# Widening the edge-weight ring and the scatter index table to all 128 partitions, with padded lanes for the scatter into the weight table

A Trainium2 kernel in raw Bass, reviewed for correctness before it was run.

## The reference

~~~python
import numpy as np
import jax
import jax.numpy as jnp
def _softmax(x, axis=-1):
    return jax.nn.softmax(x, axis=axis)
def _gelu(x):
    return jax.nn.gelu(x, approximate=True)
def _silu(x):
    return jax.nn.silu(x)
def _sigmoid(x):
    return jax.nn.sigmoid(x)
def _layernorm(x, axis=-1, eps=1e-05):
    m = jnp.mean(x, axis=axis, keepdims=True)
    v = jnp.var(x, axis=axis, keepdims=True)
    return (x - m) / jnp.sqrt(v + eps)
def _scatter_add(tgt, idx, src, axis=0):
    return tgt.at[idx].add(src)
def _segment_sum(src, seg, n):
    return jax.ops.segment_sum(src, seg, n)
kernel_name = 'mk_gps_d1_gnn_r8_13bfae'
def setup_inputs(seed: int=0):
    np.random.seed(seed)
    _w = jnp.asarray
    def _rec_inputs():
        import jax
        import jax.numpy as jnp
        _gk = jax.random.key(seed)
        x = -8.776e-05 + 1 * jax.random.normal(jax.random.fold_in(_gk, 1), (1250, 512), jnp.float32)
        _s = jax.random.randint(jax.random.fold_in(_gk, 2), (20000,), 0, 1250, jnp.int32)
        _d = jax.random.randint(jax.random.fold_in(_gk, 3), (20000,), 0, 1250, jnp.int32)
        _loop = jnp.arange(1250, dtype=jnp.int32)
        src = jnp.concatenate([_s, _d, _loop])
        dst = jnp.concatenate([_d, _s, _loop])
        _o = jnp.argsort(dst, stable=True)
        src = src[_o]
        dst = dst[_o]
        edge_attr_8 = jax.random.uniform(jax.random.fold_in(_gk, 11), (41250, 8), jnp.float32, 0.0, 0.999999)
        return (x, src, dst, edge_attr_8)
    x, src, dst, edge_attr_8 = _rec_inputs()
    def _L0_gnn_setup():
        import jax, jax.numpy as jnp
        import numpy as np
        N, E, D, H = (1250, 20000, 512, 8)
        HD = D // H
        SCALE = HD ** (-0.5)
        def _layernorm(x, g, b):
            mu = jnp.mean(x, axis=-1, keepdims=True)
            var = jnp.mean(jnp.square(x - mu), axis=-1, keepdims=True)
            return (x - mu) * jax.lax.rsqrt(var + 1e-05) * g + b
        key = jax.random.key(seed)
        ks = jax.random.split(key, 12)
        s = D ** (-0.5)
        return {'x': jax.random.normal(ks[0], (N, D), jnp.float32), 'edge_index': jax.random.randint(ks[1], (2, E), 0, N, jnp.int64), 'edge_weights': jax.random.uniform(ks[2], (E, H), jnp.float32), 'ln_g': jnp.ones((D,), jnp.float32), 'ln_b': jnp.zeros((D,), jnp.float32), 'Wq': jax.random.normal(ks[3], (D, D), jnp.float32) * s, 'bq': jnp.zeros((D,), jnp.float32), 'Wk': jax.random.normal(ks[4], (D, D), jnp.float32) * s, 'bk': jnp.zeros((D,), jnp.float32), 'Wv': jax.random.normal(ks[5], (D, D), jnp.float32) * s, 'bv': jnp.zeros((D,), jnp.float32), 'W1': jax.random.normal(ks[6], (D, D), jnp.float32) * s, 'b1': jnp.zeros((D,), jnp.float32), 'W2': jax.random.normal(ks[7], (D, D), jnp.float32) * s, 'b2': jnp.zeros((D,), jnp.float32)}
    _L0_gnn_all = _L0_gnn_setup()
    _L0_gnn_in = {k: v for k, v in _L0_gnn_all.items() if k in ('ln_g', 'ln_b', 'Wq', 'bq', 'Wk', 'bk', 'Wv', 'bv', 'W1', 'b1', 'W2', 'b2')}
    del _L0_gnn_all
    def _L0_mix_setup():
        import jax, jax.numpy as jnp
        import numpy as np
        B, S, DM = (4, 1024, 512)
        H = 8
        D = DM // H
        def _feature_map(t):
            return jax.nn.elu(t) + 1.0
        key = jax.random.key(seed)
        ks = jax.random.split(key, 9)
        s = 1.0 / np.sqrt(DM)
        x = jax.random.normal(ks[0], (B, S, DM), dtype=jnp.float32)
        Wq = jax.random.normal(ks[1], (DM, DM), dtype=jnp.float32) * s
        bq = jnp.zeros((DM,), dtype=jnp.float32)
        Wk = jax.random.normal(ks[2], (DM, DM), dtype=jnp.float32) * s
        bk = jnp.zeros((DM,), dtype=jnp.float32)
        Wv = jax.random.normal(ks[3], (DM, DM), dtype=jnp.float32) * s
        bv = jnp.zeros((DM,), dtype=jnp.float32)
        Wp = jax.random.normal(ks[4], (DM, DM), dtype=jnp.float32) * s
        bp = jnp.zeros((DM,), dtype=jnp.float32)
        return {'x': x, 'Wq': Wq, 'bq': bq, 'Wk': Wk, 'bk': bk, 'Wv': Wv, 'bv': bv, 'Wp': Wp, 'bp': bp}
    _L0_mix_all = _L0_mix_setup()
    _L0_mix_in = {k: v for k, v in _L0_mix_all.items() if k in ('Wq', 'bq', 'Wk', 'bk', 'Wv', 'bv', 'Wp', 'bp')}
    del _L0_mix_all
    def _L0_ffn_setup():
        import jax, jax.numpy as jnp
        import numpy as np
        MARK_AX = 0
        OPCODE_BASE = 16
        OP_SHL = OPCODE_BASE + 23
        OP_SHR = OPCODE_BASE + 24
        ALU_LO = 64
        ALU_HI = 80
        AX_CARRY_LO = 96
        OUTPUT_LO = 128
        OUTPUT_HI = 144
        B, SEQ, D = (8, 4096, 512)
        key = jax.random.key(seed)
        ks = jax.random.split(key, 6)
        x = jax.random.uniform(ks[0], (B, SEQ, D), dtype=jnp.float32) * 0.4
        mark = (jax.random.uniform(ks[1], (B, SEQ)) < 0.75).astype(jnp.float32)
        op_sel = jax.random.randint(ks[2], (B, SEQ), 0, 3)
        lo = jax.random.randint(ks[3], (B, SEQ), 0, 16)
        hi = jax.random.randint(ks[4], (B, SEQ), 0, 16)
        sa = jax.random.randint(ks[5], (B, SEQ), 0, 16)
        oh = lambda idx: jax.nn.one_hot(idx, 16, dtype=jnp.float32)
        x = x.at[..., MARK_AX].set(mark)
        x = x.at[..., OP_SHL].set((op_sel == 1).astype(jnp.float32))
        x = x.at[..., OP_SHR].set((op_sel == 2).astype(jnp.float32))
        x = x.at[..., ALU_LO:ALU_LO + 16].set(oh(lo))
        x = x.at[..., ALU_HI:ALU_HI + 16].set(oh(hi))
        x = x.at[..., AX_CARRY_LO:AX_CARRY_LO + 16].set(oh(sa))
        return {'x_bd': x}
    _L0_ffn_all = _L0_ffn_setup()
    _L0_ffn_in = {k: v for k, v in _L0_ffn_all.items() if k in ()}
    del _L0_ffn_all
    return {'x': x, 'src': src, 'dst': dst, 'edge_attr_8': edge_attr_8, 'L0_gnn_ln_g': _L0_gnn_in['ln_g'], 'L0_gnn_ln_b': _L0_gnn_in['ln_b'], 'L0_gnn_Wq': _L0_gnn_in['Wq'], 'L0_gnn_bq': _L0_gnn_in['bq'], 'L0_gnn_Wk': _L0_gnn_in['Wk'], 'L0_gnn_bk': _L0_gnn_in['bk'], 'L0_gnn_Wv': _L0_gnn_in['Wv'], 'L0_gnn_bv': _L0_gnn_in['bv'], 'L0_gnn_W1': _L0_gnn_in['W1'], 'L0_gnn_b1': _L0_gnn_in['b1'], 'L0_gnn_W2': _L0_gnn_in['W2'], 'L0_gnn_b2': _L0_gnn_in['b2'], 'L0_mix_Wq': _L0_mix_in['Wq'], 'L0_mix_bq': _L0_mix_in['bq'], 'L0_mix_Wk': _L0_mix_in['Wk'], 'L0_mix_bk': _L0_mix_in['bk'], 'L0_mix_Wv': _L0_mix_in['Wv'], 'L0_mix_bv': _L0_mix_in['bv'], 'L0_mix_Wp': _L0_mix_in['Wp'], 'L0_mix_bp': _L0_mix_in['bp']}
def reference(x, src, dst, edge_attr_8, L0_gnn_ln_g, L0_gnn_ln_b, L0_gnn_Wq, L0_gnn_bq, L0_gnn_Wk, L0_gnn_bk, L0_gnn_Wv, L0_gnn_bv, L0_gnn_W1, L0_gnn_b1, L0_gnn_W2, L0_gnn_b2, L0_mix_Wq, L0_mix_bq, L0_mix_Wk, L0_mix_bk, L0_mix_Wv, L0_mix_bv, L0_mix_Wp, L0_mix_bp):
    import jax
    import jax.numpy as jnp
    def _L0_gnn_ref(x, edge_index, edge_weights, ln_g, ln_b, Wq, bq, Wk, bk, Wv, bv, W1, b1, W2, b2):
        import jax, jax.numpy as jnp
        import numpy as np
        N, E, D, H = (1250, 20000, 512, 8)
        HD = D // H
        SCALE = HD ** (-0.5)
        def _layernorm(x, g, b):
            mu = jnp.mean(x, axis=-1, keepdims=True)
            var = jnp.mean(jnp.square(x - mu), axis=-1, keepdims=True)
            return (x - mu) * jax.lax.rsqrt(var + 1e-05) * g + b
        origin, destination = (edge_index[0], edge_index[1])
        x_norm = _layernorm(x, ln_g, ln_b)
        q = (x_norm @ Wq + bq).reshape(N, H, HD)
        k = (x_norm @ Wk + bk).reshape(N, H, HD)
        v = (x_norm @ Wv + bv).reshape(N, H, HD)
        scores = jnp.einsum('ehd,ehd->eh', q[origin], k[destination]) * SCALE
        ws = scores * edge_weights
        seg_max = jax.ops.segment_max(ws, origin, num_segments=N)
        seg_max = jnp.where(jnp.isfinite(seg_max), seg_max, 0.0)
        e = jnp.exp(ws - seg_max[origin])
        denom = jax.ops.segment_sum(e, origin, num_segments=N)
        att = e / (denom[origin] + 1e-16)
        weighted_values = att[:, :, None] * v[destination]
        values = jax.ops.segment_sum(weighted_values, origin, num_segments=N)
        values = values.reshape(N, D)
        values = (values @ W1 + b1) @ W2 + b2
        return x + values
    def _L0_mix_ref(x, Wq, bq, Wk, bk, Wv, bv, Wp, bp):
        import jax, jax.numpy as jnp
        import numpy as np
        B, S, DM = (4, 1024, 512)
        H = 8
        D = DM // H
        def _feature_map(t):
            return jax.nn.elu(t) + 1.0
        b, s, _ = x.shape
        q = _feature_map(x @ Wq + bq).reshape(b, s, H, D)
        k = _feature_map(x @ Wk + bk).reshape(b, s, H, D)
        v = (x @ Wv + bv).reshape(b, s, H, D)
        kv = jnp.einsum('bshd,bshe->bhde', k, v)
        z = 1.0 / jnp.einsum('bshd,bhd->bsh', q, k.sum(axis=1))
        out = jnp.einsum('bshd,bhde,bsh->bshe', q, kv, z)
        out = out.reshape(b, s, H * D)
        return out @ Wp + bp
    def _L0_ffn_ref(x_bd):
        import jax, jax.numpy as jnp
        import numpy as np
        MARK_AX = 0
        OPCODE_BASE = 16
        OP_SHL = OPCODE_BASE + 23
        OP_SHR = OPCODE_BASE + 24
        ALU_LO = 64
        ALU_HI = 80
        AX_CARRY_LO = 96
        OUTPUT_LO = 128
        OUTPUT_HI = 144
        B, SEQ, D = (8, 4096, 512)
        hot = x_bd > 0.5
        first16 = lambda off: jnp.argmax(hot[..., off:off + 16], axis=-1).astype(jnp.int32)
        lo = first16(ALU_LO)
        hi = first16(ALU_HI)
        sa = first16(AX_CARRY_LO)
        val = lo + 16 * hi
        shl = jnp.left_shift(val, sa) & 255
        shr = jnp.right_shift(val, sa)
        mark = hot[..., MARK_AX]
        is_shl = hot[..., OP_SHL]
        is_shr = jnp.logical_and(hot[..., OP_SHR], jnp.logical_not(is_shl))
        act_shl = jnp.logical_and(mark, is_shl)
        act_shr = jnp.logical_and(mark, is_shr)
        active = jnp.logical_or(act_shl, act_shr)
        res = jnp.where(act_shl, shl, jnp.where(act_shr, shr, 0))
        res = jnp.clip(res, 0, 255)
        rlo = res & 15
        rhi = res >> 4
        amp = 2.0 * active.astype(x_bd.dtype)
        add_lo = amp[..., None] * jax.nn.one_hot(rlo, 16, dtype=x_bd.dtype)
        add_hi = amp[..., None] * jax.nn.one_hot(rhi, 16, dtype=x_bd.dtype)
        out = x_bd.at[..., OUTPUT_LO:OUTPUT_LO + 16].add(add_lo)
        out = out.at[..., OUTPUT_HI:OUTPUT_HI + 16].add(add_hi)
        return out
    edge_index = jnp.stack([src, dst])
    xn = _layernorm(x, axis=-1)
    x = x + _L0_gnn_ref(xn, edge_index, edge_attr_8, L0_gnn_ln_g, L0_gnn_ln_b, L0_gnn_Wq, L0_gnn_bq, L0_gnn_Wk, L0_gnn_bk, L0_gnn_Wv, L0_gnn_bv, L0_gnn_W1, L0_gnn_b1, L0_gnn_W2, L0_gnn_b2) + _L0_mix_ref(xn[None], L0_mix_Wq, L0_mix_bq, L0_mix_Wk, L0_mix_bk, L0_mix_Wv, L0_mix_bv, L0_mix_Wp, L0_mix_bp)[0]
    x = x + _L0_ffn_ref(_layernorm(x, axis=-1)[None])[0]
    return x
_drawn_inputs = setup_inputs
def setup_inputs(seed=0):
    import zlib
    import numpy as np
    out = dict(_drawn_inputs(seed))
    spreads = {'L0_gnn_ln_g': (1.0, 0.2),
     'L0_gnn_ln_b': (0.0, 0.1),
     'L0_gnn_bq': (0.0, 0.8),
     'L0_gnn_bk': (0.0, 0.8),
     'L0_gnn_bv': (0.0, 0.1),
     'L0_gnn_b1': (0.0, 0.1),
     'L0_gnn_b2': (0.0, 0.1),
     'L0_mix_bq': (0.0, 2.0),
     'L0_mix_bk': (0.0, 2.0),
     'L0_mix_bv': (0.0, 0.1),
     'L0_mix_bp': (0.0, 0.1)}
    factors = {'L0_mix_Wq': 21.937, 'L0_mix_Wk': 8.0, 'L0_mix_Wv': 3.879}
    for name, (base, spread) in spreads.items():
        noise = np.random.default_rng([zlib.crc32(name.encode()), seed]).standard_normal(out[name].shape)
        drawn = base * np.exp(spread * noise) if base else spread * noise
        out[name] = jnp.asarray(drawn.astype(out[name].dtype))
    for name, factor in factors.items():
        out[name] = (out[name] * factor).astype(out[name].dtype)
    return out
~~~

## The kernel before

This version passed the check below.

Parts that the change does not touch are left out, as marked.

~~~python
import concourse.bass as bass
from concourse import mybir
from contextlib import ExitStack
F32 = mybir.dt.float32
BF16 = mybir.dt.bfloat16
I32 = mybir.dt.int32
U32 = mybir.dt.uint32
ALU = mybir.AluOpType
ACT = mybir.ActivationFunctionType
AX = mybir.AxisListType
N, D, H = 1250, 512, 8
HD = D // H
E = 41250
P = 128
NT = 10
NP = NT * P
LAST = N - (NT - 1) * P
KC = D // P
PIECES = ((0, 4), (4, 4), (8, 2))
HV = HD + 1
SCALE = HD ** -0.5
EPS = 1e-5
RNE = 12582912.0
QL = 125
CJ = 15
NCH = 22
CE = QL * CJ
HALO = 65
WIN = HALO + CJ
RING = 11
X = 110
COLS = N + X
CELLS = NP * COLS
FAR = 4.0e6
EMPTY = 1.2345678
BIG = 2.0 ** 126
FLOOR = -9.0e37
SLOTS = 16
AHEAD = tuple(57 * k + 85 for k in range(NCH))
EDGE = tuple(min(a, N) for a in AHEAD[:-1]) + (COLS,)
PARTS = tuple(-(-(b - a) // 57) for a, b in zip((0,) + EDGE, EDGE))
GROUPS = ((0, 512), (512, 512), (1024, COLS - 1024))
READY = (10, 19, 22)
NW = 3 * NT
NU = NW * 4
GT = E // QL
SW = D + 2 * H
SB = (0, 1, 6)
FIN = ((0, 8), (8, 2))
def rows_of(t):
    return LAST if t == NT - 1 else P
def cols_of(j):
    return PIECES[j][1] * P
def blocks(g):
    d0, n = GROUPS[g]
    return ((0, P, 8), (P, LAST, 9), (N - d0, X, None)) if g == 2 else tuple((i * P, P, d0 // P + i) for i in range(4))
def on_act(u):
    return u // 4 >= NT and u % 4 in (0, 1)
def emptied(k):
    return 16 * sum(PARTS[k % 4:k + 1:4])
class Count:
    def __init__(self, eng, sem):
        self.eng, self.sem, self.n = eng, sem, 0
    def inc(self, instruction):
        instruction.then_inc(self.sem, 1)
        self.n += 1
    def link(self, instruction):
        self.inc(instruction)
        self.eng.wait_ge(self.sem, self.n)
TAU = [("x", 0, k) for k in range(KC)]
for _j, (_t0, _n) in enumerate(PIECES):
    if _j < 2:
        TAU += [("x", _j + 1, k) for k in range(KC)]
    TAU += [("k", _t0 + i) for i in range(_n)]
TAU_OF = {what: i for i, what in enumerate(TAU)}
PROJ = []
for _j, (_t0, _n) in enumerate(PIECES):
    PROJ += [("q", _j, m) for m in range(KC)] + [("k", _j, m) for m in range(KC)] + [("v", _t0 + i) for i in range(_n)]
for _j, (_t0, _n) in enumerate(PIECES):
    PROJ += [("mq", _j, m) for m in range(KC)]
    for i in range(_n):
        PROJ += [("mk", _t0 + i), ("mv", _t0 + i)]
PROJ += [("ball",)] + [("w1t", m) for m in range(KC)] + [("den", j) for j in range(3)] + [("kvt",)]
PROJ += [("w12", 0), ("w12", 1), ("zt",), ("w12", 2), ("w12", 3)] + [("kvw", k) for k in range(KC)]
PROJ += [("zs", 0), ("zs", 1)]
for _t in range(NT):
    PROJ += [("my", _t)] + ([("zs", _t + 2)] if _t + 2 < NT else [])
PROJ_OF = {what: i for i, what in enumerate(PROJ)}
def gps_layer(nc, x, src, dst, w_edge, ln_g, ln_b, Wq, bq, Wk, bk, Wv, bv, W1, b1, W2, b2,
              mWq, mbq, mWk, mbk, mWv, mbv, mWp, mbp, out):
    ctx = ExitStack()
    with ctx:
        ctx.enter_context(nc.allow_non_contiguous_dma(reason="columns of biases; rows of edges"))
        def sb(name, shape, dt=F32):
            return ctx.enter_context(nc.sbuf_tensor(name, shape, dt))
        def sem(name):
            return ctx.enter_context(nc.semaphore(name))
        def dram(name, shape):
            return nc.dram_tensor(name, shape, F32).ap()
        w_tab = dram("w_tab", [CELLS, H])
        kv_rows = dram("kv_rows", [N, 2 * D])
        q_rows = dram("q_rows", [NP, D])
        state = dram("state", [NP, SW])
        XRES = sb("XRES", [P, NT, D])
        KT = sb("KT", [P, KC, N])
        QT = sb("QT", [P, KC, NP])
        V = sb("V", [P, NT, D])
        QMN = sb("QMN", [P, KC * NP])
        pay = sb("pay", [QL, RING, CJ, H])
        idx = sb("idx", [QL, NCH, CJ], U32)
        oc = sb("oc", [QL, NCH, CJ])
        dc = sb("dc", [QL, NCH, CJ])
        AR = sb("AR", [P, 21568])
        ident = sb("ident", [P, P])
        identb = sb("identb", [P, P], BF16)
        ztile = sb("ztile", [P, 57 * H])
        tri = sb("tri", [QL, QL])
        ones = sb("ones", [QL, P])
        iota = sb("iota", [P, P])
        lane = sb("lane", [P, 1])
        limits = sb("limits", [P, NCH])
        bias_row = [sb(f"bias_row{i}", [P, D]) for i in range(3)]
        cols = sb("cols", [P, 6, KC])
        qbias = sb("qbias", [P, KC])
        kbias = sb("kbias", [P, KC])
        mqneg = sb("mqneg", [P, KC])
        eps_c = sb("eps_c", [P, 1])
        MV = sb("MV", [P, NT, 2])
        stat = sb("stat", [P, 6])
        sq = sb("sq", [P, 2, NT])
        r1 = sb("r1", [P, NT])
        r2 = sb("r2", [P, NT])
        v2 = sb("v2", [P, NT])
        shift = sb("shift", [P, NT])
        gain = sb("gain", [P, NT])
        viol = sb("viol", [QL, 12])
        flag = sb("flag", [1, 1], I32)
        top = sb("top", [QL, 2, SLOTS])
        e_idx = sb("e_idx", [QL, SLOTS], U32)
        w_idx = sb("w_idx", [QL, SLOTS], U32)
        wx = sb("wx", [QL, SLOTS, H])
        xd = sb("xd", [X, NT], U32)
        MX = [sb(f"MX{g}", [P, NT, H]) for g in range(3)]
        DG = [sb(f"DG{g}", [P, NT, H]) for g in range(3)]
        den = sb("den", [P, NT, H])
        nmx = sb("nmx", [P, 4, 2])
        df = sb("df", [P, 2, H])
        rd = sb("rd", [P, 2, H])
        down16 = sb("down16", [P, 16])
        lstat = sb("lstat", [P, 6])
        lmv = sb("lmv", [P, NT, 2])
        lr = sb("lr", [P, 4, NT])
        idle = sb("idle", [1, 2])
        def ar(a, n, parts=P):
            return AR[0:parts, a:a + n]
        slot = [ar(2048 * i, 2048).rearrange("p (k n) -> p k n", k=KC) for i in range(4)]
        xnT = ar(8192, 5120).rearrange("p (k n) -> p k n", k=KC)
        x2T = [ar(13312 + 2048 * i, 2048).rearrange("p (k n) -> p k n", k=KC) for i in range(2)]
        ta = ar(17408, 2048).rearrange("p (t d) -> p t d", t=4)
        stg = [ar(19520 + 512 * i, 512) for i in range(2)]
        crow = ar(19520, P, 6 * KC)
        KM = [ar(13312 + 512 * i, 512) for i in range(2)]
        VM = [ar((14336, 19456)[i], 520).rearrange("p (h c) -> p h c", h=H) for i in range(2)]
        zK = ar(19976, 512)
        eK = ar(20488, 512)
        eQ = [ar(17408 + 1024 * i, 512) for i in range(2)]
        rQ = [ar(17920 + 1024 * i, 512) for i in range(2)]
        KVW = ar(8192, 2048).rearrange("p (k n) -> p k n", k=KC)
        W1T = ar(10240, 2048).rearrange("p (k n) -> p k n", k=KC)
        sWq, sWk, sWv, sMq = slot
        sMk, sMv, sMp, sW1 = slot[0], slot[1], slot[2], slot[3]
        sW2 = ar(14856, 2048).rearrange("p (k n) -> p k n", k=KC)
        W12 = slot[1]
        kvBD = ar(12288, 512).rearrange("p (k n) -> p k n", k=KC)
        kvT = ar(12800, 512).rearrange("p (k n) -> p k n", k=KC)
        ksE = ar(17408, KC * H).rearrange("p (k h) -> p k h", k=KC)
        dT = ar(17952, NP, H)
        zN = ar(21032, NT * H).rearrange("p (t h) -> p t h", t=NT)
        zb = [ar(19520 + 512 * i, 512) for i in range(2)]
        iota_i = ar(20544, 330).bitcast(I32)
        steps1250 = ar(20874, 330)
        lists = ar(21204, 10 * SLOTS, QL).rearrange("p (i s) -> p i s", s=SLOTS)
        QM = QMN[:, :].rearrange("p (k n) -> p k n", k=KC)
        num = QMN[:, :].rearrange("p (t d) -> p t d", t=NT)
        key = QMN[0:QL, 0:NCH * WIN].rearrange("p (k w) -> p k w", w=WIN)
        r2B = QMN[:, 1760:3040]
        same = QMN[0:QL, 3040:3520].bitcast(BF16).rearrange("p (j h) -> p j h", j=CJ)
        loser = QMN[0:QL, 3520:3850].rearrange("p (k j) -> p k j", k=NCH)
        e1 = QMN[0:QL, 4000:4330]
        e2 = QMN[0:QL, 4330:4660]
        zeq = QMN[0:QL, 4330:4660].rearrange("p (k j) -> p k j", k=NCH)
        cell = QMN[0:QL, 4660:4990].rearrange("p (k j) -> p k j", k=NCH)
        oneslot = QMN[0:QL, 0:SLOTS * X].rearrange("p (s x) -> p s x", s=SLOTS)
        oc1 = QMN[0:QL, 4000:4160].rearrange("p (c s) -> p c s", c=NT)
# ... lines 195 to 198 left out
        adj = QMN[0:QL, 3056:3066]
        sW = V[0:QL, 0:4, :].rearrange("p t d -> p (t d)")[:, 0:NCH * WIN].bitcast(I32).rearrange("p (k w) -> p k w", w=WIN)
        dW = V[0:QL, 4:8, :].rearrange("p t d -> p (t d)")[:, 0:NCH * WIN].bitcast(I32).rearrange("p (k w) -> p k w", w=WIN)
        dwin = KT[0:QL, 0:2, :].rearrange("p k n -> p (k n)")[:, 0:NCH * WIN].rearrange("p (k w) -> p k w", w=WIN)
        dtmp = QMN[0:QL, 4000:4330].rearrange("p (k j) -> p k j", k=NCH)
        wchk = V[0:QL, 0:6, :].rearrange("p t d -> p (t d)")[:, 0:330 * H].rearrange("p (t h) -> p t h", h=H)
        PT = [[ar(1024 * i + 512 * hh, 512) for hh in range(2)] for i in range(2)]
# ... lines 206 to 231 left out
        g_new = ar(20032, SW, QL)
        g_o, g_d, g_wi = (ar(20560 + i, 1, QL).bitcast(U32) for i in range(3))
        g_rec = ar(20563, H)
        g_init = ar(20571, SW)
        bank = [ctx.enter_context(nc.psum_tensor(f"bank{i}", [P, 512], F32)) for i in range(8)]
        s_const = sem("consts_ready")
        s_zt = sem("empty_tile_ready")
        s_pad = sem("pads_ready")
        s_edges = sem("edges_loaded")
        s_x = [sem(f"x_loaded{j}") for j in range(3)]
# ... lines 242 to 250 left out
        s_empty = [sem(f"emptied{i}") for i in range(4)]
        s_pay = [sem(f"weights_of_edges{i}") for i in range(4)]
        s_idx = sem("cells_ready")
        s_sc = [sem(f"scattered{i}") for i in range(2)]
        s_lists = sem("losers_listed")
# ... lines 256 to 287 left out
        s_mqn = sem("mix_q_min")
        s_mqe = sem("mix_q_parts")
        s_qm = sem("mix_q_ready")
        s_mkn = sem("mix_k_min")
        s_mke = sem("mix_k_exp")
        s_km = sem("mix_k_ready")
        s_kv = sem("mix_kv_summed")
        s_kve = sem("mix_kv_ready")
        s_z = sem("mix_z_ready")
        s_zb = sem("mix_z_copied")
        s_wl = [sem(f"tile_loaded{i}") for i in range(2)]
        s_pen = sem("mask_ready")
        s_s = sem("scores_ready")
        s_ttr = sem("weighted_ready")
        s_nm = sem("shift_ready")
        s_exp = sem("exp_ready")
        s_t = sem("probs_transposed")
        s_ea = sem("even_probs_ready")
        s_ed = sem("odd_probs_ready")
        s_pv = sem("values_summed")
        s_vfa = sem("first_values_kept")
        s_vfd = sem("values_merged")
        s_df = sem("shift_change_ready")
        s_fo = sem("shift_factor_ready")
        s_r = sem("inverse_ready")
        s_fp = sem("factor_spread")
        s_fd = sem("factor_taken")
        s_rb = sem("inverse_copied")
        s_rp = sem("inverse_spread")
        s_tb = sem("valuesT_ready")
        s_y = sem("y_ready")
        s_yd = sem("y_taken")
        s_var = sem("var_ready")
        s_sqr = sem("root_ready")
        s_fin = sem("final_ready")
        s_out = sem("out_stored")
        s_lg = sem("final_gain_ready")
        s_o = sem("final_normed")
        s_g0 = sem("general_rows_ready")
        s_gl = sem("general_edges_loaded")
        s_gq = sem("general_q_stored")
        s_g1 = sem("general_edges_taken")
        s_gg = sem("general_rows_gathered")
        s_gp = sem("general_products_ready")
        s_g2 = sem("general_weighted")
        s_g3 = sem("general_shifted")
        s_ga = sem("general_exp_ready")
        s_g4 = sem("general_weights_ready")
        s_g5 = sem("general_state_ready")
        s_gw = sem("general_state_stored")
        s_gf = sem("general_state_loaded")
        s_g6 = sem("general_values_ready")
        s_g7 = sem("general_added")
        s_gd = sem("general_dve_chain")
        s_kxp = sem("loser_k_transposed")
        s_kxe = sem("loser_k_ready")
        block = ctx.enter_context(nc.Block())
        wv = lambda a: a.rearrange("(k p) n -> p k n", p=P)
        colv = lambda a: a.rearrange("(k p) -> p k", p=P)
        def view(ap, offset, dims):
            return bass.AP(tensor=ap.tensor, offset=offset, ap=[list(d) for d in dims])
        def scattered(eng, k):
            for i in range(2):
                n = (k + 1 - i) // 2
                if n > 0:
                    eng.wait_ge(s_sc[i], 16 * CJ * n)
        def taken(eng, what):
            r = PROJ_OF[what]
            eng.wait_ge(s_pf[r % 4], r // 4 + 1)
        @block.sync
        def _(sp):
            tabz = w_tab.rearrange("(p r c) h -> p r (c h)", p=P, r=NT)
            wq = w_edge.rearrange("(k q j) h -> k q j h", k=NCH, q=QL)
            def load_edges():
                for a, to in ((src, sW), (dst, dW)):
                    sp.dma_start(to[:, 1:NCH, :], view(a, CE - HALO, ((CJ, QL), (CE, NCH - 1), (1, WIN)))).then_inc(s_edges, 16)
                    sp.dma_start(to[5:QL, 0, :], view(a, 5 * CJ - HALO, ((CJ, QL - 5), (1, WIN)))).then_inc(s_edges, 16)
                sp.wait_ge(s_pad, 1)
                for a, to in ((src, sW), (dst, dW)):
                    for q in range(5):
                        sp.dma_start(to[q:q + 1, 0, HALO - CJ * q:WIN], view(a, 0, ((1, 1), (1, CJ * (q + 1))))).then_inc(s_edges, 16)
            def empty(k):
                if k == 0:
                    sp.wait_ge(s_zt, 1)
                if k >= 4:
                    sp.wait_ge(s_empty[k % 4], emptied(k - 4))
                a = EDGE[k - 1] if k else 0
                n = (EDGE[k] - a) * H
                parts = PARTS[k]
                for i in range(parts):
                    b, m = a * H + n // parts * i, n // parts
                    sp.dma_start(tabz[:, :, b:b + m], ztile[:, 0:m].unsqueeze(1).to_broadcast([P, NT, m])).then_inc(s_empty[k % 4], 16)
            def load_weights_of_edges(k):
                if k > 4:
                    scattered(sp, max(k - RING + 1, (k - 3) * 5 // 8))
                sp.dma_start(pay[:, k % RING, :, :], wq[k]).then_inc(s_pay[k % 4], 16)
            sp.dma_start(sWk, wv(Wk)).then_inc(s_w4[1], 16)
            load_edges()
            for k in range(3):
                load_weights_of_edges(k)
                empty(k)
            sp.wait_ge(s_idx, 1)
            sp.dma_start(wchk, w_edge.rearrange("(p t) h -> p t h", p=QL)).then_inc(s_chk, 16)
            load_weights_of_edges(3)
            empty(3)
            for k in range(4, NCH):
                sp.wait_ge(s_pay[k % 4], 16 * (k // 4))
                load_weights_of_edges(k)
                empty(k)
            tabw = w_tab.rearrange("(t p c) h -> t p (c h)", p=P, c=COLS)
            def load_tile(w):
                g, c = w // NT, w % NT
                d0, n = GROUPS[g]
                if c == 0:
                    scattered(sp, READY[g])
                    if g == 2:
                        sp.wait_ge(s_xs, 16 * SLOTS)
                if w == 0:
                    sp.wait_ge(s_pr, PROJ_OF["kvw", KC - 1] + 1)
                if w >= 2:
                    sp.wait_ge(s_ttr, 8 * (w - 1))
                sp.dma_start(Wt[w % 2][:, 0:n, :].rearrange("p d h -> p (d h)"), tabw[c, :, d0 * H:(d0 + n) * H]).then_inc(s_wl[w % 2], 16)
            def store(b):
                sp.wait_ge(s_fin, b + 1)
                c0, n = FIN[b]
                if b:
                    sp.dma_start(out[(NT - 1) * P:N, :], XRES[0:LAST, NT - 1, :]).then_inc(s_out, 16)
                    n -= 1
                sp.dma_start(out[c0 * P:(c0 + n) * P, :].rearrange("(t p) d -> p t d", p=P), XRES[:, c0:c0 + n, :]).then_inc(s_out, 16)
            sp.wait_ge(s_flag, 1)
            with sp.If(sp.value_load(flag[0:1, 0:1], min_val=0, max_val=P) > 0):
                scattered(sp, NCH - 1)
                sp.wait_ge(s_xs, 16 * SLOTS)
            for w in range(NW):
                load_tile(w)
            for b in range(2):
                store(b)
            sp.wait_ge(s_out, 48)
        @block.gpsimd
        def _(pool):
            pool.memset(ztile[:, :], EMPTY).then_inc(s_zt, 1)
            pool.memset(ident[:, :], 0.0).then_inc(s_const, 1)
            pool.memset(tri[:, :], 1.0).then_inc(s_const, 1)
            pool.memset(ones[:, :], 1.0).then_inc(s_const, 1)
            pool.memset(eps_c[:, :], EPS).then_inc(s_const, 1)
            pool.iota(iota_i[:, :], [[1250, 330]], base=1, channel_multiplier=0).then_inc(s_const, 1)
            pool.wait_ge(s_const, 5)
            pool.affine_select(out=ident[:, :], in_=ident[:, :], compare_op=ALU.not_equal, fill=1.0,
                               base=0, pattern=[[-1, P]], channel_multiplier=1).then_inc(s_const, 1)
            pool.affine_select(out=tri[:, :], in_=tri[:, :], compare_op=ALU.is_gt, fill=0.0,
                               base=0, pattern=[[1, QL]], channel_multiplier=-1).then_inc(s_const, 1)
            pool.tensor_copy(steps1250[:, :], iota_i[:, :]).then_inc(s_const, 1)
            pool.wait_ge(s_const, 8)
            pool.iota(iota_i[:, 0:P], [[1, P]], base=0, channel_multiplier=0).then_inc(s_const, 1)
            pool.iota(iota_i[:, P:P + NCH], [[57, NCH]], base=85, channel_multiplier=0).then_inc(s_const, 1)
            pool.iota(iota_i[:, 200:201], [[1, 1]], base=0, channel_multiplier=CJ).then_inc(s_const, 1)
            pool.wait_ge(s_const, 11)
            pool.tensor_copy(iota[:, :], iota_i[:, 0:P]).then_inc(s_const, 1)
            pool.tensor_copy(limits[:, :], iota_i[:, P:P + NCH]).then_inc(s_const, 1)
            pool.tensor_copy(lane[:, :], iota_i[:, 200:201]).then_inc(s_const, 1)
            for k in range(NCH):
                if k >= 2:
                    pool.wait_ge(s_sc[k % 2], 16 * CJ * (k // 2))
                pool.wait_ge(s_empty[k % 4], emptied(k))
                pool.wait_ge(s_pay[k % 4], 16 * (k // 4 + 1))
                pool.wait_ge(s_idx, k + 1)
                for j in range(CJ):
                    pool.indirect_dma_start(out=w_tab, out_offset=bass.IndirectOffsetOnAxis(ap=idx[:, k, j:j + 1], axis=0),
                                            in_=pay[:, k % RING, j, :], in_offset=None,
                                            bounds_check=CELLS - 1, oob_is_err=False).then_inc(s_sc[k % 2], 16)
            pool.wait_ge(s_lists, 2)
            for j in range(SLOTS):
                pool.indirect_dma_start(out=wx[:, j, :], out_offset=None, in_=w_edge,
# ... lines 461 to 506 left out
            for i in range(2):
                pool.wait_ge(s_sc[i], 16 * CJ * NCH // 2)
            pool.wait_ge(s_xs, 16 * SLOTS)
            pool.wait_ge(s_xd, 1)
# ... lines 511 to 975 left out
                for hh in range(2):
                    pe.wait_ge(s_exp, 2 * u + hh + 1)
                    if u:
                        pe.wait_ge((s_ea, s_ed)[hh], u)
                    for i, (a, rws, _) in enumerate(blocks(g)):
                        last = nc.tensor.transpose(bank[2 + hh][0:rws, i * P:(i + 1) * P], ws[u % 3][hh][:, a:a + rws], ident[:, :])
                    last.then_inc(s_t, 1)
            def values(u):
                w, p = u // 4, u % 4
                g, c = w // NT, w % NT
                pe.wait_ge(s_ea, u + 1)
                pe.wait_ge(s_ed, u + 1)
                if p == 0 and w >= 2:
                    if w - 2 < NT:
                        pe.wait_ge(s_vfa, w - 1)
                    else:
                        pe.wait_ge(s_vfd, w - 1 - NT)
                bl = blocks(g)
                for i, (a, rws, t) in enumerate(bl):
                    for hh in range(2):
                        h = 2 * p + hh
                        v = V[0:rws, t, h * HD:(h + 1) * HD] if t is not None else KVx[c % 3][0:rws, D + h * HD:D + (h + 1) * HD]
                        last = mm(bank[4 + w % 2][64 * hh:64 * hh + 64, p * P:(p + 1) * P], v, PT[u % 2][hh][0:rws, i * P:(i + 1) * P],
                                  start=(i == 0), stop=(i == len(bl) - 1))
                last.then_inc(s_pv, 1)
            def turn(f, done):
                for p in range(KC):
                    last = nc.tensor.transpose(bank[7][:, p * P:(p + 1) * P], f[:, p * P:(p + 1) * P], ident[:, :])
                last.then_inc(done, 1)
            def factor(w):
                if 2 * NT - 2 <= w < NW - 2:
                    pe.wait_ge(s_kxe, w - 2 * NT + 3)
                elif w >= NW - 2:
                    pe.wait_ge(s_yd, w - 2 * NT)
                elif w > NT:
                    pe.wait_ge(s_fd, w - NT)
                pe.wait_ge(s_fo, w - NT + 1)
                turn(fo, s_fp)
            def inverse(w):
                pe.wait_ge(s_rb, w - 2 * NT + 1)
                pe.wait_ge(s_fd, w - NT + 1)
                turn(tb, s_rp)
            def ffn(c):
                pe.wait_ge(s_tb, c + 1)
                for k in range(KC):
                    last = mm(bank[7][:, :], tb[:, k * P:(k + 1) * P], W12[:, k, :], start=(k == 0), stop=(k == KC - 1))
                last.then_inc(s_y, 1)
            def loser_k(c):
                pe.wait_ge(s_kvx[c % 3], 16 * (c // 3 + 1))
                pe.wait_ge(s_fd, min(NT - 2 + c, NT))
                if c >= 3:
                    pe.wait_ge(s_yd, c - 2)
                for k in range(KC):
                    last = nc.tensor.transpose(bank[7][:, k * X:(k + 1) * X], KVx[c % 3][0:X, k * P:(k + 1) * P], ident[0:X, 0:X])
                last.then_inc(s_kxp, 1)
            for u in range(NU + 6):
                w, p = u // 4, u % 4
                if u < NU:
                    scores(u)
                if 2 <= u <= NU + 1:
                    transposes(u - 2)
                if 3 <= u <= NU + 2:
                    values(u - 3)
                if p == 1 and NT < w <= NW:
                    factor(w - 1)
                if p == 2 and 2 * NT < w <= NW:
                    inverse(w - 1)
                if p == 3 and 2 * NT < w <= NW:
                    ffn(w - 1 - 2 * NT)
                if p == 0 and 2 * NT - 1 <= w < NW - 1:
                    loser_k(w + 1 - 2 * NT)
        @block.vector
        def _(dve):
            ch = Count(dve, s_d)
            v = nc.vector
            ch.link(v.memset(sW[0:5, 0, :], -1))
            v.memset(dW[0:5, 0, :], -1).then_inc(s_pad, 1)
            v.memset(XRES[96:P, NT - 1, :], 0.0).then_inc(s_xpad, 1)
            v.memset(viol[:, :], 0.0)
            v.memset(wx[:, :, :], 0.0)
            def edges():
                dve.wait_ge(s_edges, 16 * 14)
                v.tensor_copy(oc[:, :, :], sW[:, :, HALO:WIN])
                ch.link(v.tensor_copy(dc[:, :, :], dW[:, :, HALO:WIN]))
                v.scalar_tensor_tensor(out=key, in0=sW, scalar=float(N), in1=dW, op0=ALU.mult, op1=ALU.add)
                v.tensor_copy(dwin, dW)
                ch.link(v.scalar_tensor_tensor(out=cell, in0=oc[:, :, :], scalar=float(COLS), in1=dc[:, :, :], op0=ALU.mult, op1=ALU.add))
            def detect(k):
                span = view(key, key.offset + k * WIN + 1, (key.ap[0], (1, CJ), (1, HALO - 1)))
                ch.link(v.tensor_tensor(same, span, key[:, k, HALO:WIN].unsqueeze(2).to_broadcast([QL, CJ, HALO - 1]), ALU.is_equal))
                ch.link(v.tensor_reduce(loser[:, k, :], same, AX.X, ALU.max))
                ch.link(v.scalar_tensor_tensor(out=loser[:, k, :], in0=dc[:, k, :], scalar=float(AHEAD[k]), in1=loser[:, k, :], op0=ALU.is_ge, op1=ALU.max))
                v.scalar_tensor_tensor(out=idx[:, k, :], in0=loser[:, k, :], scalar=FAR, in1=cell[:, k, :], op0=ALU.mult, op1=ALU.add).then_inc(s_idx, 1)
            def order_checks():
                ch.link(v.tensor_tensor(dtmp, dwin[:, :, HALO:WIN], dwin[:, :, HALO - 1:WIN - 1], ALU.is_lt))
                ch.link(v.tensor_reduce(viol[:, 1:2], dtmp, AX.XY, ALU.max))
                ch.link(v.tensor_tensor(dtmp, dwin[:, :, HALO:WIN], dwin[:, :, 0:CJ], ALU.is_equal))
                ch.link(v.tensor_reduce(viol[:, 2:3], dtmp, AX.XY, ALU.max))
            def marker_check():
                dve.wait_ge(s_chk, 16)
                ch.link(v.tensor_scalar(zeq[:, :, :].rearrange("p k j -> p (k j)"), wchk[:, :, 0], EMPTY, None, ALU.is_equal))
                ch.link(v.tensor_reduce(viol[:, 6:7], zeq, AX.XY, ALU.max))
            def place_checks():
                ch.link(v.tensor_tensor(dtmp, dc[:, :, :], limits[0:QL, :].unsqueeze(2).to_broadcast([QL, NCH, CJ]), ALU.is_ge))
                ch.link(v.tensor_reduce(viol[:, 3:4], dtmp, AX.XY, ALU.max))
                for i in range(2):
                    ch.link(v.tensor_reduce(viol[:, 4 + i:5 + i], dc[:, READY[i]:NCH, :], AX.XY, ALU.min))
                    ch.link(v.tensor_scalar(viol[:, 4 + i:5 + i], viol[:, 4 + i:5 + i], float(GROUPS[i + 1][0]), None, ALU.is_lt))
            def moments(j):
                t0, n = PIECES[j]
                dve.wait_ge(s_xb if j == 0 else s_x[j], 32 if j == 2 else 16)
                for t in range(t0, t0 + n):
                    if t == 2:
                        dve.wait_ge(s_x[0], 16)
                    ch.link(v.bn_stats(stat[:, :], XRES[:, t, :]))
                    ch.inc(v.bn_aggr(MV[:, t, :], stat[:, :]))
                    dve.wait_ge(s_d, ch.n)
                v.memset(df[:, 0, 0:1], 0.0).then_inc(s_mvr, n)
                dve.wait_ge(s_sq1, j + 1)
                a, b = t0, t0 + n
                ch.link(v.reciprocal(r1[:, a:b], sq[:, 0, a:b]))
                ch.link(v.tensor_tensor(v2[:, a:b], r1[:, a:b], r1[:, a:b], ALU.mult))
                v.tensor_tensor(v2[:, a:b], v2[:, a:b], MV[:, a:b, 1], ALU.mult).then_inc(s_v2, 1)
                v.scalar_tensor_tensor(out=shift[:, a:b], in0=MV[:, a:b, 0], scalar=-1.0, in1=r1[:, a:b], op0=ALU.mult, op1=ALU.mult)
                ch.link(v.tensor_scalar(gain[:, a:b], r1[:, a:b], 1.0, None, ALU.add))
            def normed(j):
                t0, n = PIECES[j]
                if j:
                    dve.wait_ge(s_tt, TAU_OF["x", j - 1, KC - 1] + 1)
                for i in range(n):
                    t = t0 + i
                    v.tensor_scalar(ta[:, i, :], XRES[:, t, :], MV[:, t, 0:1], r1[:, t:t + 1], ALU.subtract, ALU.mult).then_inc(s_xn, 1)
                dve.wait_ge(s_sq2, j + 1)
                v.reciprocal(r2[:, t0:t0 + n], sq[:, 1, t0:t0 + n]).then_inc(s_r2, 1)
            def take_x(j):
                t0, n = PIECES[j]
                if j == 2:
                    dve.wait_ge(s_pr, PROJ_OF["v", 3] + 1)
                dve.wait_ge(s_r2b, j + 1)
                for k in range(KC):
                    tau = TAU_OF["x", j, k]
                    dve.wait_ge(s_ta, tau + 1)
                    v.scalar_tensor_tensor(out=x2T[j % 2][:, k, 0:n * P], in0=xnT[:, k, t0 * P:(t0 + n) * P], scalar=cols[:, 0, k:k + 1],
                                           in1=r2B[:, t0 * P:(t0 + n) * P], op0=ALU.mult, op1=ALU.mult).then_inc(s_td, 1)
            def fold(i):
                dve.wait_ge(s_bp, i + 1)
                if i == 0:
                    ch.link(v.tensor_tensor(qbias[:, :], bank[7][:, 0:KC], cols[:, 2, :], ALU.add))
                    v.tensor_scalar(qbias[:, :], qbias[:, :], SCALE, None, ALU.mult).then_inc(s_be, 1)
                elif i == 1:
                    v.tensor_tensor(kbias[:, :], bank[7][:, KC:2 * KC], cols[:, 3, :], ALU.add).then_inc(s_be, 1)
                    dve.wait_ge(s_be, 2)
                else:
                    dve.wait_ge(s_row, 48)
                    ch.link(v.tensor_tensor(bias_row[0][:, :], bank[7][:, :], bias_row[0][:, :], ALU.add))
            def take_k(j, m):
                t0, n = PIECES[j]
                a, b = t0 * P, min((t0 + n) * P, N)
                r = PROJ_OF["k", j, m]
                dve.wait_ge(s_pr, r + 1)
                v.tensor_scalar(KT[:, m, a:b], bank[2 + r % 4][:, 0:b - a], kbias[:, m:m + 1], None, ALU.add).then_inc(s_pf[r % 4], 1)
            def take_v(t):
                r = PROJ_OF["v", t]
                dve.wait_ge(s_pr, r + 1)
                v.tensor_tensor(V[:, t, :], bank[2 + r % 4][:, :], bias_row[0][:, :], ALU.add).then_inc(s_pf[r % 4], 1)
            dve.wait_ge(s_const, 14)
            v.tensor_copy(identb[:, :], ident[:, :])
            moments(0)
            dve.wait_ge(s_colp, 1)
            v.tensor_copy(cols[:, :, :].rearrange("p i k -> p (i k)"), bank[7][:, 32:32 + 6 * KC]).then_inc(s_cols, 1)
# ... lines 1146 to 1186 left out
            for i, c in enumerate((dc, oc)):
                ch.link(v.tensor_tensor(e1, flat(c[:, :, :]), steps1250[0:QL, :], ALU.add))
                ch.link(v.tensor_tensor(e1, e1, flat(loser), ALU.mult))
                ch.link(v.max(top[:, i, 0:8], e1))
                ch.link(v.match_replace(e2, top[:, i, 0:8], e1, 0.0))
                ch.link(v.max(top[:, i, 8:16], e2))
            ch.link(v.tensor_reduce(viol[:, 7:8], flat(loser), AX.X, ALU.add))
            ch.link(v.tensor_scalar(viol[:, 7:8], viol[:, 7:8], float(SLOTS), None, ALU.is_gt))
            ok, rest, pf, dl, ol, tc_, chn, ei, sl, bad = (lists[:, i, :] for i in range(10))
            ch.link(v.tensor_scalar(ok, top[:, 0, :], 0.5, None, ALU.is_gt))
            ch.link(v.tensor_scalar(bad, ok, -1.0, -FAR, ALU.add, ALU.mult))
            ch.link(v.tensor_scalar(rest, top[:, 0, :], -1.0, None, ALU.add))
            whole(pf, rest, (N - 1) / 2, N)
            ch.link(v.scalar_tensor_tensor(out=dl, in0=pf, scalar=-float(N), in1=rest, op0=ALU.mult, op1=ALU.add))
            ch.link(v.tensor_scalar(rest, top[:, 1, :], -1.0, None, ALU.add))
            ch.link(v.scalar_tensor_tensor(out=ol, in0=pf, scalar=-float(N), in1=rest, op0=ALU.mult, op1=ALU.add))
            whole(chn, pf, (CJ - 1) / 2, CJ)
            whole(tc_, ol, (P - 1) / 2, P)
            ch.link(v.scalar_tensor_tensor(out=ei, in0=chn, scalar=float(CE - CJ), in1=pf, op0=ALU.mult, op1=ALU.add))
            ch.link(v.tensor_scalar(ei, ei, lane[0:QL, 0:1], None, ALU.add))
            v.tensor_tensor(e_idx[:, :], ei, bad, ALU.add).then_inc(s_lists, 1)
# ... lines 1208 to 1303 left out
            def general():
# ... lines 1305 to 1317 left out
                with dve.Fori(0, GT) as i:
# ... lines 1319 to 1327 left out
                    gc.link(v.tensor_reduce(g_last, g_prod[0:QL, 0:QL], AX.X, ALU.max))
                    gc.link(v.scalar_tensor_tensor(out=g_wi, in0=g_last, scalar=FAR, in1=g_of, op0=ALU.mult, op1=ALU.add))
                    dve.wait_ge(s_gg, i * 48 + 48)
                    gc.link(v.tensor_tensor(g_prod[0:QL, :], g_q[0:QL, :], g_kv[:, 0:D], ALU.mult))
# ... lines 1332 to 1506 left out
_INS = ['x', 'src', 'dst', 'edge_attr_8', 'L0_gnn_ln_g', 'L0_gnn_ln_b', 'L0_gnn_Wq', 'L0_gnn_bq', 'L0_gnn_Wk', 'L0_gnn_bk',
        'L0_gnn_Wv', 'L0_gnn_bv', 'L0_gnn_W1', 'L0_gnn_b1', 'L0_gnn_W2', 'L0_gnn_b2', 'L0_mix_Wq', 'L0_mix_bq',
        'L0_mix_Wk', 'L0_mix_bk', 'L0_mix_Wv', 'L0_mix_bv', 'L0_mix_Wp', 'L0_mix_bp']
_OUTS = [((N, D), 'float32')]
def kernel(**inputs):
# ... lines 1512 to 1517 left out
    for name in _INS:
        a = _np.ascontiguousarray(inputs[name])
        arrays[f"in_{name}_dram"] = a
        args.append(nc.dram_tensor(f"in_{name}_dram", a.shape, _mybir.dt.from_np(a.dtype), kind="ExternalInput").ap())
    for i, (shape, dtype) in enumerate(_OUTS):
        dt = _mybir.dt.from_np(_np.dtype(dtype))
        args.append(nc.dram_tensor(f"out_{i}_dram", shape, dt, kind="ExternalOutput").ap())
# ... lines 1525 to 1529 left out
~~~

## The change

The scatter of edge weights into `w_tab` ran from 125-partition tiles, a count that divides poorly over the 16 DMA engines. `pay` and `idx` are widened to 128 partitions so that each indirect DMA covers the full height. The three extra lanes carry zero payload and an index of `FAR`, which lies above `bounds_check`, so they write nothing. The loads and the index computation keep to the first `QL` lanes, and the edge loader waits for the payload padding before any weights are loaded.

~~~diff
--- before.py
+++ after.py
@@ -105,10 +105,10 @@
         KT = sb("KT", [P, KC, N])
         QT = sb("QT", [P, KC, NP])
         V = sb("V", [P, NT, D])
         QMN = sb("QMN", [P, KC * NP])
-        pay = sb("pay", [QL, RING, CJ, H])
-        idx = sb("idx", [QL, NCH, CJ], U32)
+        pay = sb("pay", [P, RING, CJ, H])
+        idx = sb("idx", [P, NCH, CJ], U32)
         oc = sb("oc", [QL, NCH, CJ])
         dc = sb("dc", [QL, NCH, CJ])
         AR = sb("AR", [P, 21568])
         ident = sb("ident", [P, P])
@@ -361,9 +361,9 @@
             def load_edges():
                 for a, to in ((src, sW), (dst, dW)):
                     sp.dma_start(to[:, 1:NCH, :], view(a, CE - HALO, ((CJ, QL), (CE, NCH - 1), (1, WIN)))).then_inc(s_edges, 16)
                     sp.dma_start(to[5:QL, 0, :], view(a, 5 * CJ - HALO, ((CJ, QL - 5), (1, WIN)))).then_inc(s_edges, 16)
-                sp.wait_ge(s_pad, 1)
+                sp.wait_ge(s_pad, 2)
                 for a, to in ((src, sW), (dst, dW)):
                     for q in range(5):
                         sp.dma_start(to[q:q + 1, 0, HALO - CJ * q:WIN], view(a, 0, ((1, 1), (1, CJ * (q + 1))))).then_inc(s_edges, 16)
             def empty(k):
@@ -379,9 +379,9 @@
                     sp.dma_start(tabz[:, :, b:b + m], ztile[:, 0:m].unsqueeze(1).to_broadcast([P, NT, m])).then_inc(s_empty[k % 4], 16)
             def load_weights_of_edges(k):
                 if k > 4:
                     scattered(sp, max(k - RING + 1, (k - 3) * 5 // 8))
-                sp.dma_start(pay[:, k % RING, :, :], wq[k]).then_inc(s_pay[k % 4], 16)
+                sp.dma_start(pay[0:QL, k % RING, :, :], wq[k]).then_inc(s_pay[k % 4], 16)
             sp.dma_start(sWk, wv(Wk)).then_inc(s_w4[1], 16)
             load_edges()
             for k in range(3):
                 load_weights_of_edges(k)
@@ -1049,9 +1049,11 @@
             ch = Count(dve, s_d)
             v = nc.vector
             ch.link(v.memset(sW[0:5, 0, :], -1))
             v.memset(dW[0:5, 0, :], -1).then_inc(s_pad, 1)
+            v.memset(pay[96:P, :, :, :], 0.0).then_inc(s_pad, 1)
             v.memset(XRES[96:P, NT - 1, :], 0.0).then_inc(s_xpad, 1)
+            v.memset(idx[96:P, :, :], int(FAR))
             v.memset(viol[:, :], 0.0)
             v.memset(wx[:, :, :], 0.0)
             def edges():
                 dve.wait_ge(s_edges, 16 * 14)
@@ -1064,9 +1066,9 @@
                 span = view(key, key.offset + k * WIN + 1, (key.ap[0], (1, CJ), (1, HALO - 1)))
                 ch.link(v.tensor_tensor(same, span, key[:, k, HALO:WIN].unsqueeze(2).to_broadcast([QL, CJ, HALO - 1]), ALU.is_equal))
                 ch.link(v.tensor_reduce(loser[:, k, :], same, AX.X, ALU.max))
                 ch.link(v.scalar_tensor_tensor(out=loser[:, k, :], in0=dc[:, k, :], scalar=float(AHEAD[k]), in1=loser[:, k, :], op0=ALU.is_ge, op1=ALU.max))
-                v.scalar_tensor_tensor(out=idx[:, k, :], in0=loser[:, k, :], scalar=FAR, in1=cell[:, k, :], op0=ALU.mult, op1=ALU.add).then_inc(s_idx, 1)
+                v.scalar_tensor_tensor(out=idx[0:QL, k, :], in0=loser[:, k, :], scalar=FAR, in1=cell[:, k, :], op0=ALU.mult, op1=ALU.add).then_inc(s_idx, 1)
             def order_checks():
                 ch.link(v.tensor_tensor(dtmp, dwin[:, :, HALO:WIN], dwin[:, :, HALO - 1:WIN - 1], ALU.is_lt))
                 ch.link(v.tensor_reduce(viol[:, 1:2], dtmp, AX.XY, ALU.max))
                 ch.link(v.tensor_tensor(dtmp, dwin[:, :, HALO:WIN], dwin[:, :, 0:CJ], ALU.is_equal))
~~~

## The check

The check is the build for the chip, then a run in the instruction-level simulator with its race detector on. The run must end, and the outputs must be finite and agree with the reference within bounds. The ways it can end:

A. it passes
B. a data race: two accesses to the same memory (SBUF, PSUM or DRAM) that nothing orders, a PSUM bank conflict among them
C. a semaphore race: a wait that different increments can meet, or an increment or clear that is not ordered with a wait and can change what the wait sees
D. deadlock or hang: instructions wait on each other for ever, whether the build finds the cycle, the simulator stops, or the run times out
E. NaN or inf turns up in an output or on the way
F. wrong values: finite, but they differ from the reference by more than the check allows
G. a read of memory that was never written or still holds another tile's data, or an access out of bounds
H. the build refuses the kernel: no space, an operand or instruction that the hardware rules do not allow, or a check of the builder such as low-precision accumulation
I. the chip stops the program with an error

## The review, before the run

**`pay`, vector memset against loads.** `v.memset(pay[96:P, :, :, :], 0.0)` covers partitions 96 to 127 of all eleven ring slots. The loads write `pay[0:QL, k % RING, :, :]`, so the two overlap on 96 to 124, and a late memset would erase real weights.

The sync engine's order is `sWk`, then `load_edges()`, then `load_weights_of_edges(0)`. `load_edges()` now holds `sp.wait_ge(s_pad, 2)`. The visible increments of `s_pad` are one from the `dW` memset and one from the `pay` memset, so the value 2 needs both. No load can be issued before the memset is complete. The `sW` memset is still covered, because `ch.link` waits for it before the `dW` memset.

**`pay`, reads by the scatter.** Lanes 125 to 127 are written only by the memset. The chain is memset, `s_pad`, load, `s_pay`, Pool's `wait_ge(s_pay[k % 4], ...)`, so the order is transitive. Ring reuse is unchanged. The load for k ≥ 11 waits for `scattered(sp, max(k - RING + 1, ...))`, which covers chunk k-11, the last reader of that slot. The pads are never rewritten.

**`idx`, memset against `detect`.** `v.memset(idx[96:P, :, :], int(FAR))` has no increment. It overlaps `detect(k)`'s write of `idx[0:QL, k, :]` on 96 to 124. Both are on the vector engine, with several `ch.link` waits between them in `edges()` and `detect`. Pool reads after `wait_ge(s_idx, k + 1)`, an increment on a later instruction of the same in-order engine.

The passing version relies on the same pattern. `memset(wx)` has no increment and is followed by Pool's gather into `wx` after `s_lists`. The copy into `oc` is read after a link on `dc` only. This is still the place that deserves the least trust, since lanes 125 to 127 of `idx` have no semaphore of their own.

**Bounds.** CELLS = 1280 × 1360 = 1,740,800 and the pad index is 4,000,000, so the pads fall above `bounds_check=CELLS - 1` and `oob_is_err=False` drops them. Real losers already use `FAR + cell`, at most about 5.74 million, so this path was exercised before. The padding lanes share one index, but none of them writes.

**Value and dtype.** 4,000,000 is below 2^24, so it is exact through fp32, and it fits `U32`. An integer memset on a 32-bit integer view was already used for `sW` with -1.

**Uninitialised reads.** The scatter now reads 128 lanes of `idx[:, k, j:j + 1]` and `pay[:, k % RING, j, :]`. Lanes 0 to 124 come from `detect` and the load, and lanes 125 to 127 from the memsets, for every k, j and slot.

**Shapes and partitions.** The memsets start at 96 and span 32 partitions, like the existing `XRES[96:P, ...]`. `wq[k]` is [125, 15, 8] and matches `pay[0:QL, ...]`. `detect` pairs `idx[0:QL]` with 125-lane operands. A use of either tensor at full height against a 125-lane operand in the unseen lines would be refused, but none appears in what is shown.

**Semaphores of the scatter.** Each chunk still issues 15 DMAs of +16, or 240 on `s_sc[k % 2]`. Pool waits for 240 × (k // 2) before reusing a parity, so only one chunk per semaphore is in flight and the exact totals hold.

**DMA spread.** The Trainium skill's DMA page says the engine count is the largest number up to 16 that divides the slowest dimension. That gives 5 for 125 and 16 for 128. More engines finish independently, but no order here rests on queue order. Readers wait for full counts. In-flight rows rise only from 3750 to 3840.

**Deadlock.** The new memsets wait on nothing beyond the first link, so `s_pad` reaches 2. `s_edges` still receives 4 + 10 = 14 increments of 16.

**Space and numerics.** An SBUF tensor reserves its bytes on all partitions whatever its height, so the footprint does not change. No arithmetic on real lanes changes.

Chances: A 88%, B 4%, C 1%, D 1%, E 1%, F 2%, G 1%, H 2%, I 0%.

Forecast: A

## The result

The version passed the check. It also gave the right result on a Trainium2 chip.

## An earlier try

An earlier version of this change read memory that it had not written, or went out of bounds:

~~~text
RuntimeError: Attempt to read data for sbuf tensor pay (id: 11) accessed memory that's partially uninitialized
~~~

From that version to this one:

~~~diff
--- before.py
+++ after.py
@@ -356,19 +356,19 @@
             eng.wait_ge(s_pf[r % 4], r // 4 + 1)
         @block.sync
         def _(sp):
             tabz = w_tab.rearrange("(p r c) h -> p r (c h)", p=P, r=NT)
             wq = w_edge.rearrange("(k q j) h -> k q j h", k=NCH, q=QL)
             def load_edges():
                 for a, to in ((src, sW), (dst, dW)):
                     sp.dma_start(to[:, 1:NCH, :], view(a, CE - HALO, ((CJ, QL), (CE, NCH - 1), (1, WIN)))).then_inc(s_edges, 16)
                     sp.dma_start(to[5:QL, 0, :], view(a, 5 * CJ - HALO, ((CJ, QL - 5), (1, WIN)))).then_inc(s_edges, 16)
-                sp.wait_ge(s_pad, 1)
+                sp.wait_ge(s_pad, 2)
                 for a, to in ((src, sW), (dst, dW)):
                     for q in range(5):
                         sp.dma_start(to[q:q + 1, 0, HALO - CJ * q:WIN], view(a, 0, ((1, 1), (1, CJ * (q + 1))))).then_inc(s_edges, 16)
             def empty(k):
                 if k == 0:
                     sp.wait_ge(s_zt, 1)
                 if k >= 4:
                     sp.wait_ge(s_empty[k % 4], emptied(k - 4))
                 a = EDGE[k - 1] if k else 0
@@ -1042,22 +1042,23 @@
                     inverse(w - 1)
                 if p == 3 and 2 * NT < w <= NW:
                     ffn(w - 1 - 2 * NT)
                 if p == 0 and 2 * NT - 1 <= w < NW - 1:
                     loser_k(w + 1 - 2 * NT)
         @block.vector
         def _(dve):
             ch = Count(dve, s_d)
             v = nc.vector
-            v.memset(idx[96:P, :, :], int(FAR))
             ch.link(v.memset(sW[0:5, 0, :], -1))
             v.memset(dW[0:5, 0, :], -1).then_inc(s_pad, 1)
+            v.memset(pay[96:P, :, :, :], 0.0).then_inc(s_pad, 1)
             v.memset(XRES[96:P, NT - 1, :], 0.0).then_inc(s_xpad, 1)
+            v.memset(idx[96:P, :, :], int(FAR))
             v.memset(viol[:, :], 0.0)
             v.memset(wx[:, :, :], 0.0)
             def edges():
                 dve.wait_ge(s_edges, 16 * 14)
                 v.tensor_copy(oc[:, :, :], sW[:, :, HALO:WIN])
                 ch.link(v.tensor_copy(dc[:, :, :], dW[:, :, HALO:WIN]))
                 v.scalar_tensor_tensor(out=key, in0=sW, scalar=float(N), in1=dW, op0=ALU.mult, op1=ALU.add)
                 v.tensor_copy(dwin, dW)
                 ch.link(v.scalar_tensor_tensor(out=cell, in0=oc[:, :, :], scalar=float(COLS), in1=dc[:, :, :], op0=ALU.mult, op1=ALU.add))
~~~

## Which parts matter

Each of these was run through the same check:

- the change without its part at lines 365 to 365 (from `sp.wait_ge(s_pad, 1)`) of the kernel before: failed with a data race ("RaceCondition: Single-core race (core 0) / WRITE(pay) without proper synchronization with prior op WRITE(pay) which is DVE instruction #3, but this WRITE is only synchronized with DVE instructions through #2. The current op is SDMA packets on HWDGE queue of SP (qSPDynamicHW) engines 0,1,2,3,4 (#15 on engine 0). / Prior Instruction I-7491 : DVE Memset out=[dt.float32@pay_set+126720:[[1320, 32], [1, 1320]]] mode=Const constant=0  update:S[pads_ready]++1")
- the change without its part at lines 383 to 383 (from `sp.dma_start(pay[:, k % RING, :, :], wq[k]).then_inc(s_pay[k % 4], 16)`) of the kernel before: was refused by the build ("AssertionError: in_.size() = 15000, out.size() = 15360 in_.shape = (125, 15, 8), out.shape = (128, 15, 8) /   line 1527, in kernel: gps_layer(nc, *args) /   line 357, in gps_layer: @block.sync")
- the change without its part at lines 1053 to 1054 (from `v.memset(XRES[96:P, NT - 1, :], 0.0).then_inc(s_xpad, 1)`) of the kernel before: deadlocked ("DeadlockException: Deadlock detected! / simulate(): machine quiescent with 59 timeline(s) still parked — deadlock: /   core 0 I-1678: parked on SemWait { wait: SyncWait { sync_type: semaphore, id: 153, ant_name: Some("moments_ready"), wait_mode: sem_ge_imm, wait_value: Some(10), wait_reg: None }, receive_overhead_ns: 8 }")

## Why

The change holds because every write that touches the three new lanes is ordered before the accesses that overlap it, and those lanes are dropped by the scatter.

**Weights erased by the padding.** `v.memset(pay[96:P, :, :, :], 0.0).then_inc(s_pad, 1)` writes lanes 96 to 127, and the loads write `pay[0:QL, k % RING, :, :]`. They overlap on lanes 96 to 124. The vector engine raises `s_pad` twice, first on the `dW` memset and then on the `pay` memset. The sync engine passes `sp.wait_ge(s_pad, 2)` inside `load_edges()`, which precedes every weight load in its program. With the wait put back to 1 the check reported a race. The load was then ordered only after DVE instruction #2, while the memset is #3. The reported offset 126720 is 96 × 1320, so it names exactly this memset.

**Lanes read but never written.** The scatter reads `pay[:, k % RING, j, :]` at full height. The earlier try had no memset of `pay` and stopped with "partially uninitialized". An index above the bound therefore does not excuse the payload in the simulator. The loads fill lanes 0 to 124 only, and the memset supplies 125 to 127 for all eleven slots.

**Count of `s_pad`.** Without both added memsets, but with the wait still at 2, the program deadlocked. By the code, the sync engine loads `sWk`, issues four edge DMAs, and then stops at `s_pad` 2. The `dW` memset raises it only to 1, and no other increment is shown. `s_edges` then stays at 64. `edges()` on the vector engine waits for 224, so the vector engine waits for the sync engine, which waits for an increment that no longer exists. The call of `edges()` is in a part left out. The message prints only one parked waiter, on `moments_ready`, so this chain is read from the code.

**Matching shapes.** Without the `0:QL` slice on the load the build refused 15000 elements against 15360. The same slice on `idx` in `detect` was not run separately.

**Index padding.** `v.memset(idx[96:P, :, :], int(FAR))` overlaps `detect`'s write on lanes 96 to 124 and carries no increment. It precedes linked vector instructions, and Pool waits on `s_idx`, raised by a later instruction of the same engine. The race message speaks of being synchronized with DVE instructions "through #2". That wording suggests that the detector treats a wait on one vector instruction as covering those before it, and the full version raised no race here.

**Value of the padding.** The pad index 4,000,000 exceeds `CELLS - 1`, which is 1,740,799, and `oob_is_err=False` drops the lane. A pad inside the table would have let a lane write zeros over a cell (not run).

**Not settled.** No run removes the `idx` memset alone: the run that removed it removed the `pay` memset too and deadlocked first. The earlier try issued the `idx` memset first on the vector engine; nothing printed shows whether its later place matters. No timing is shown, so any gain in speed is open.

## On a chip

This version also gave the right result on a Trainium2 chip, so for the run made there the result is known to be right. The simulator pass says nothing of how many DMA engines the 128-lane indirect scatter uses: the Trainium skill's page "DMA: Bandwidth & Descriptors" gives a divisor rule, but notes that the GpSimd path departs from it for some direct copies.

## The review in hindsight

The forecast was right. The deciding step was "so the value 2 needs both. No load can be issued before the memset is complete." The run with the wait put back to 1 confirms it with a race between exactly those two writes. The point that lanes 125 to 127 are "written only by the memset" matches the earlier try's failure.

The review ranked the `idx` memset as least trusted, and the full version passed without a race there.

One omission does not touch the outcome. "That gives 5 for 125 and 16 for 128" is applied to the scatter without checking that the rule covers an indirect DMA issued from Pool. The skill page itself lists an exception on the GpSimd path, for some direct copies, and shows no figure for an indirect one. The race message does show engines 0 to 4 for the 125-lane load, but that load runs on the sync queue.

## What to carry to other kernels

When a tile is widened beyond the lanes that carry data, initialise the extra lanes of every operand the DMA reads, the payload as well as the index: in the simulator a dropped lane still counts as a read. If the padding write starts below the first new lane, it overlaps real data, so order it before the first load and check that the wait ahead of that load cannot be met without the increment of the padding write or of a later vector compute instruction or drain. Then slice each producer that still covers the old height; the build compares the element counts of a DMA's two sides.
